# Graph layer: edge-message aggregation, block attention, MLP and LayerNorm

A Trainium2 kernel in raw Bass, and a series of changes to it. Each change is traced through the code, then its result is given.

The edges are handled as 512 pairs of 128-edge tiles: rows of `x` arrive by gathers on Pool into `k.xg` or row by row on SP and ACT into `k.rows`, `seed` on the vector engine adds a bias row into a PSUM bank, PE adds the edge product, and ACT applies Relu. Pool's stream is unrolled over the gathered pairs and the others over 264 turns, in which PE also sums messages per destination group, and attention heads and node blocks run at turns fixed by plan tables. `FETCHED` lists the pairs fetched row by row and `GATHERED` all others. Order between engines comes only from semaphores: `s_row` and `s_xg` for arrived rows, `s_seed` for consumed pairs, `s_prod` and `s_msg` for products and messages, `s_y`, `s_out` and `s_xn` for output units. If the `bad_i` flag is set, a general path recomputes the layer's output, with the attention output taken from `oT_dram`.

## The inputs

The reference program's inputs, by name, type and shape:

~~~text
x: float32 [8192, 256]
src: int32 [131072]
dst: int32 [131072]
edge_attr_64: float32 [131072, 64]
L0_gnn_w_e: float32 [64, 256]
L0_gnn_b_e: float32 [256]
L0_gnn_w1: float32 [256, 256]
L0_gnn_b1: float32 [256]
L0_gnn_w2: float32 [256, 256]
L0_gnn_b2: float32 [256]
L0_gnn_bn1_g: float32 [256]
L0_gnn_bn1_b: float32 [256]
L0_gnn_in_w: float32 [768, 256]
L0_gnn_in_b: float32 [768]
L0_gnn_out_w: float32 [256, 256]
L0_gnn_out_b: float32 [256]
L0_gnn_bn2_g: float32 [256]
L0_gnn_bn2_b: float32 [256]
L0_gnn_m_w1: float32 [256, 512]
L0_gnn_m_b1: float32 [512]
L0_gnn_m_w2: float32 [512, 256]
L0_gnn_m_b2: float32 [256]
L0_gnn_bn3_g: float32 [256]
L0_gnn_bn3_b: float32 [256]
~~~

## The kernel

This version passes the check below. Parts that the changes do not touch are left out, as marked.

~~~python
from contextlib import ExitStack
import concourse.bass as bass
from concourse import mybir
fp32 = mybir.dt.float32
i32 = mybir.dt.int32
ALU = mybir.AluOpType
ACT = mybir.ActivationFunctionType
AX = mybir.AxisListType
N, C, E, ED = 8192, 256, 131072, 64
H, NPG = 4, 32
DH = C // H
CC = C // 128
P = 128
TG = 8
GE = TG * P
NG = E // GE
PG = TG // 2
NP = NG * PG
IT = 32
GI = NG // IT
TI = GI * PG // 2
ND = NP // 2
NB = N // IT
NX = 7
NM = 8
NEA = 3
AHEAD = 3
SLACK = 1
BN_SCALE = 1.0 / (1.0 + 1e-5) ** 0.5
LN_EPS = 1e-5
PER = N // NG
SUB = 4
TS = TG // SUB
W = P // SUB
GW = 2 * NPG
FULL = 512
NJ = N // FULL
RB = FULL // P
V_INB, V_B1, V_B2, V_G1, V_A1, V_OB, V_G2, V_A2, V_MB1, V_MB2, V_G3, V_A3 = (
    0, 6, 8, 10, 12, 14, 16, 18, 20, 24, 26, 28)
NV = 30
NXT, NOT = 3, 2
ROWS, LOADED = 2 * P, 16
SP_ROWS, SP_TURNS, SP_LEAD = 8, 242, 9
ACT_ROWS, ACT_CYCLE, ACT_LEAD = 3, 83, 6
SCALE_TURN, FOLD_TURN, BIAS_TURN = 9, 11, 12
HEADS = {"q": (0, 1), "k": (2, 3), "sc": (4, 6), "soft": (5, 7), "v": (8, 9), "av": (11, 13)}
HEADS_EARLY = {"q": (0, 1), "k": (2, 3), "sc": (4, 5), "soft": (5, 6), "v": (7, 8), "av": (9, 10)}
def heads_base(J):
    return max(16 * J - 12, 12 * J)
BLOCKS = [(FULL * J, FULL) for J in range(12)] + [
    (6144 + 256 * n, 256) for n in range(6)] + [(7680 + 128 * n, 128) for n in range(4)]
NODES = {"w1": (0, 1), "B": (3, 5), "z": (4, 6), "m1": (7, 8, 9, 10), "m2": (11, 13),
         "T": (14, 15), "log": (15, 16), "y": (16, 17), "xn": (8, 9), "out": (17, 18)}
NODES_256 = {"w1": (0,), "B": (1,), "z": (2,), "m1": (2, 3), "m2": (4,), "T": (5,), "log": (6,),
             "y": (7,), "xn": (2,), "out": (8,)}
FIRST_256 = {12: 211, 13: 217, 14: 223, 15: 229, 16: 235, 17: 243}
# ... lines 58 to 61 left out
         "log": (255,), "y": (256,), "xn": (), "out": (257,)},
    20: {"w1": (254,), "B": (255,), "z": (256,), "m1": (256,), "m2": (257,), "T": (258,),
         "log": (259,), "y": (260,), "xn": (252,), "out": (261,)},
    21: {"w1": (256,), "B": (257,), "z": (258,), "m1": (258,), "m2": (259,), "T": (260,),
         "log": (260,), "y": (261,), "xn": (), "out": (262,)},
}
LASTB = 21
SUMS = {2 * n + 1: n for n in range(NG)}
TURNS = 264
CHUNKS = {"w1": CC, "B": CC, "m1": 2 * CC, "m2": CC}
def sp_turn(i):
    return 1 + i * SP_TURNS // (SP_ROWS * ROWS)
def act_turn(i):
    return 3 + i // ROWS * ACT_CYCLE + i % ROWS * (ACT_CYCLE - ACT_LEAD - 1) // ROWS
FETCHED = [2 * (sp_turn(ROWS * (n + 1) - 1) + SP_LEAD) + 1 for n in range(SP_ROWS)]
FETCHED += [2 * (act_turn(ROWS * (n + 1) - 1) + ACT_LEAD) for n in range(ACT_ROWS)]
GATHERED = [q for q in range(NP) if q not in FETCHED]
def uses(b, stage):
    w = BLOCKS[b][1]
    if stage == "T":
        return max(1, w // 256)
    return max(1, CHUNKS[stage] * w // FULL)
def before(b, stage):
    return sum(uses(n, stage) for n in range(b))
def chunks(b, stage, use):
    w = BLOCKS[b][1]
    per = CHUNKS[stage] // uses(b, stage)
    return [(per * use + n, slice(n * w, (n + 1) * w)) for n in range(per)]
def nodes_in(turn, stages):
    found = []
    for b in range(len(BLOCKS)):
        if b < 12:
            plan, base = NODES, 16 * b + 19
        elif b < 18:
            plan, base = NODES_256, FIRST_256[b]
        else:
            plan, base = NODES_128[b], 0
        found += [(b, s, n) for s in stages for n, at in enumerate(plan[s]) if base + at == turn]
    return found
def heads_in(turn, stages):
    found = []
    for J in range(NJ):
        plan = HEADS_EARLY if J < 3 else HEADS
        found += [(J, s, n) for s in stages for n, at in enumerate(plan[s])
                  if heads_base(J) + at == turn]
    return found
def covering(first, last):
    return max(b for b, (n0, w) in enumerate(BLOCKS) if n0 < last and n0 + w > first)
def stores_before(unit):
    return sum(2 if 256 * u >= 7680 else 1 for u in range(unit % 2, unit, 2))
class Kept:
    pass
def gnn_layer(nc, t, out):
    k = Kept()
    k.t, k.out = t, out
    k.sum_dram = nc.dram_tensor("sum_dram", (N, C), fp32, kind="Internal").ap()
    k.oT_dram = nc.dram_tensor("oT_dram", (IT, P, CC, NB), fp32, kind="Internal").ap()
    with ExitStack() as ctx:
        def sb(name, shape, dt=fp32):
            return ctx.enter_context(nc.sbuf_tensor(name, shape, dt))
        k.bank = [ctx.enter_context(nc.psum_tensor(f"bank{n}", [P, 512], fp32)) for n in range(8)]
# ... lines 123 to 130 left out
        k.c0, k.c3, k.mb1 = sb("c0", [P, CC]), sb("c3", [P, CC]), sb("mb1", [P, 4])
        k.fold = sb("fold", [P, CC])
        k.base_i, k.bad_i = sb("base_i", [P, P, SUB], i32), sb("bad_i", [P, 1], i32)
        k.lohi = sb("lohi", [P, 6, SUB])
        k.bad = sb("bad", [P, 1])
        k.srcs = sb("srcs", [P, NG * TG], i32)
        k.rel = sb("rel", [P, NG, TG])
        k.we = sb("we", [P, C])
        k.iwT, k.owT = sb("iwT", [P, CC, 3 * C]), sb("owT", [P, CC, C])
        k.w1, k.w2 = sb("w1", [P, CC, C]), sb("w2", [P, CC, C])
        k.m1, k.m2 = sb("m1", [P, CC, 2 * C]), sb("m2", [P, 4, C])
        k.xg = sb("xg", [P, NX, 2 * C])
        k.rows = sb("rows", [P, 3, 2 * C])
        k.of_rows = sb("of_rows", [P, -(-len(FETCHED) * ROWS // (P * LOADED)) * LOADED], i32)
        k.ea = sb("ea", [P, NEA, 4 * P])
        k.msg = sb("msg", [P, NM, 2 * C])
        k.onehot = sb("onehot", [P, 2, TG, W])
        k.agg = sb("agg", [P, C])
        k.be_rows = k.agg
        k.xT = sb("xT", [P, NXT, CC, FULL])
        k.qT = sb("qT", [P, CC, FULL])
        k.kbd = sb("kbd", [P, CC, FULL // GW, 2, GW])
        k.vn = k.qT[:, :, :].rearrange("p c (a n) -> p (c a) n", n=C)
        k.dif, k.probT = sb("dif", [P, RB, H, NPG]), sb("probT", [P, 2, 2 * H, P])
        k.ex = k.prob = k.dif
# ... lines 156 to 168 left out
def program(nc, k):
# ... lines 170 to 172 left out
    with ExitStack() as ctx:
        def sem(name):
            return ctx.enter_context(nc.semaphore(name))
        s_src, s_src2, s_dstg, s_dstp = (sem(f"s_{n}_loaded") for n in (
            "src", "src_rest", "dst_groups", "dst_tiles"))
        s_we, s_vec, s_in, s_ow, s_w1, s_w2, s_m1, s_m2, s_gam = (
            sem(f"s_{n}_loaded") for n in ("we", "vectors", "in_w", "out_w", "w1", "w2",
                                           "m1", "m2", "gammas"))
        s_ber, s_kbd = sem("s_be_rows_loaded"), sem("s_kbd_cleared")
        s_ident, s_set, s_own = sem("s_ident"), sem("s_banks_set"), sem("s_setup_chain")
        s_base, s_baseT = sem("s_base_made"), sem("s_base_spread")
        s_scaled, s_fold, s_c0, s_mc = (sem(n) for n in ("s_weights_scaled", "s_v_bias_folded",
                                                         "s_c0_made", "s_m1_c0"))
        s_bias, s_spread = sem("s_biases_made"), sem("s_base_copied")
        s_of_rows = sem("s_of_rows_loaded")
        s_row = [[sem(f"s_rows_{n}_{two}") for two in range(2)] for n in range(len(FETCHED))]
        s_ea = [sem(f"s_edge_attr_{n}") for n in range(NEA)]
        s_xg = [sem(f"s_gathered_{n}") for n in range(NX)]
        s_seed, s_prod, s_msg = (sem(n) for n in ("s_x_seeded", "s_ea_product", "s_msg_made"))
        s_seg, s_agg, s_aggT, s_added = (sem(n) for n in (
            "s_group_summed", "s_agg_copied", "s_agg_transposed", "s_agg_added"))
        s_oh, s_part = sem("s_onehot_made"), sem("s_window_added")
        s_pre = [sem(f"s_agg_preloaded_{n}") for n in range(2)]
        s_xT = [sem(f"s_xT_loaded_{n}") for n in range(NXT)]
        s_qk, s_qkc, s_v, s_vc = (sem(n) for n in ("s_q_k", "s_q_k_copied", "s_v", "s_v_copied"))
        s_sc, s_dif, s_exp, s_prob, s_soft = (sem(n) for n in (
            "s_scores", "s_scores_shifted", "s_exp", "s_probs", "s_softmax_chain"))
# ... lines 200 to 213 left out
        def cols(b):
            w = BLOCKS[b][1]
            at = 0 if w == FULL else b % 2 * 256
            return slice(at, at + w)
        def part(b):
            n0, w = BLOCKS[b]
            return n0 // FULL, slice(n0 % FULL, n0 % FULL + w)
        def rows(b, use):
            n0, w = BLOCKS[b]
            first = n0 % 256 // P
            return n0 // 256 + use, slice(first, first + min(w, 256) // P)
        def bank(b, stage):
            if b == LASTB:
                return EA[("w1", "B", "m1", "m2", "T").index(stage) % 4]
            return k.XA if b in (18, 20) else k.XN
        def row_buffer(n):
            return n % 2 if n < SP_ROWS else 2
        def load_rows(n, i, engine):
            at = (n % (P * LOADED // ROWS)) * (ROWS // LOADED) + i // LOADED
            col = n // (P * LOADED // ROWS) * LOADED
            _, of = nc.values_load_multi_w_load_instructions(
                k.of_rows[at:at + 1, col:col + LOADED], engines=(engine,), min_val=0, max_val=N - 1,
                skip_runtime_bounds_check_because="src holds numbers of rows of x")
            return of
        @block.sync
        def _(sp):
            of_row = [()]
            def fetch_row(n, i):
                if n == 0 and i == 0:
                    sp.wait_ge(s_of_rows, 16)
                if n >= 2 and i == 0:
                    sp.wait_ge(s_seed, FETCHED[n - 2] + 1)
                if i % LOADED == 0:
                    of_row[0] = load_rows(n, i, mybir.EngineType.SP)
                two, e = i // P, i % P
                sp.dma_start(k.rows[e:e + 1, row_buffer(n), two * C:(two + 1) * C],
                             t["x"][bass.ds(of_row[0][i % LOADED], 1), :]
                             ).then_inc(s_row[n][two], 16)
            def load_ea(n):
                if n >= NEA:
                    sp.wait_ge(s_prod, 2 * (n - NEA) + 2)
                sp.dma_start(ea[:, n % NEA, :], t["ea"][n, :, :]).then_inc(s_ea[n % NEA], 16)
            def load_xT(J):
                if J >= NXT:
                    last = covering((J - NXT) * FULL, (J - NXT + 1) * FULL)
                    sp.wait_ge(s_o, before(last + 1, "B"))
                for two in range(2):
                    sp.dma_start(k.xT[:, J % NXT, :, two * NB:(two + 1) * NB],
                                 t["xT"][2 * J + two, :, :, :]).then_inc(s_xT[J % NXT], 16)
            def preload(i):
                if i >= 2:
                    sp.wait_ge(s_pre[i % 2], 16 * (i // 2))
                sp.dma_start(aggT[:, :, i * NB:(i + 1) * NB],
                             t["xT"][i, :, :, :]).then_inc(s_pre[i % 2], 16)
            sp.dma_start(k.srcs[:, 0:8 * TG], t["srcs"][:, 0:8 * TG]).then_inc(s_src, 16)
            sp.dma_start(k.dst_g[:, :], t["dst_g"]).then_inc(s_dstg, 16)
            load_ea(0)
            sp.dma_start(k.of_rows[:, :], t["of_rows"]).then_inc(s_of_rows, 16)
            sp.dma_start(k.dst_p[:, :, :], t["dst_p"]).then_inc(s_dstp, 16)
            sp.dma_start(k.srcs[:, 8 * TG:], t["srcs"][:, 8 * TG:]).then_inc(s_src2, 16)
            load_ea(1)
            load_xT(0)
            for i in range(AHEAD):
                preload(i)
            for turn in range(TURNS):
                i, p = turn // TI, turn % TI
                if turn % 2 == 1 and turn // 2 + 2 < NG:
                    load_ea(turn // 2 + 2)
                if p == 3 and i + AHEAD < IT:
                    preload(i + AHEAD)
                if turn in (2, 12):
                    load_xT(1 if turn == 2 else 2)
                if turn % 16 == 13 and NXT <= (turn + 19) // 16 < NJ:
                    load_xT((turn + 19) // 16)
                for J, _, pair in heads_in(turn - 1, ("av",)):
                    sp.wait_ge(s_oc, 2 * J + pair + 1)
                    sp.dma_start(k.oT_dram[2 * J + pair, :, :, :],
                                 k.oT[:, J % NOT, :, pair * NB:(pair + 1) * NB]
                                 ).then_inc(s_ost[J % NOT], 16)
                for b, stage, use in nodes_in(turn, ("out", "xn")):
                    unit, sub = rows(b, use)
                    if stage == "out":
                        row = BLOCKS[b][0] + use * 256
                        count = (sub.stop - sub.start) * P
                        sp.wait_ge(s_y, before(b, "T") + use + 1)
                        sp.dma_start(k.out[row:row + count, :].rearrange("(b p) c -> p b c", p=P),
                                     k.y[:, unit % 2, sub, :]).then_inc(s_out[unit % 2], 16)
                    else:
                        if unit < 2:
                            sp.wait_ge(s_scaled, 1)
                        else:
                            sp.wait_ge(s_out[unit % 2], 16 * stores_before(unit))
                        sp.dma_start(k.xn[:, unit % 2, :, :], x_blocks[unit, :, :, :]
                                     ).then_inc(s_xn[unit % 2], 16)
                for row in range(SP_ROWS * ROWS):
                    if sp_turn(row) == turn:
                        fetch_row(row // ROWS, row % ROWS)
            def stored():
                for n in range(2):
                    sp.wait_ge(s_out[n], 16 * stores_before(IT + n))
                for n in range(NOT):
                    sp.wait_ge(s_ost[n], 16 * (IT // NOT))
            with sp.If(sp.value_load(k.bad_i[0:1, 0:1], min_val=0, max_val=1) > 0):
                stored()
                sp.sem_inc(s_go, 1)
                general_sync(nc, k, g, sp)
            stored()
        @block.gpsimd
        def _(pool):
# ... lines 323 to 331 left out
            for slot, q in enumerate(GATHERED):
# ... lines 333 to 336 left out
                if slot >= NX - 1 and slot % 2 == 0:
                    pool.wait_ge(s_seed, GATHERED[slot - NX + 1] + 1)
                for n in range(2):
                    at = 2 * q + n
                    pool.indirect_dma_start(
                        xg[:, slot % NX, n * C:(n + 1) * C], None,
                        t["x"],
                        bass.IndirectOffsetOnAxis(k.srcs[:, at:at + 1], 0)
                    ).then_inc(s_xg[slot % NX], 16)
            with pool.If(pool.value_load(k.bad_i[0:1, 0:1], min_val=0, max_val=1) > 0):
                pool.wait_ge(s_go, 1)
                general_pool(nc, k, g, pool)
        @block.scalar
        def _(act):
            nc.scalar.preload_act_table_set("natural_log_exp_and_others")
            act.dma_start(k.be_rows[:, :], t["be_rows"]).then_inc(s_ber, 16)
            act.dma_start(k.we[:, :], t["we"]).then_inc(s_we, 16)
            act.dma_start(vecT[:, :], t["vec"]).then_inc(s_vec, 16)
            act.dma_start(k.iwT[:, :, :], t["in_w"]).then_inc(s_in, 16)
            act.dma_start(k.gammas[:, :, :], t["gammas"]).then_inc(s_gam, 16)
            act.dma_start(k.owT[:, :, :], t["out_w"]).then_inc(s_ow, 16)
            act.dma_start(k.w1[:, :, :], t["w1"]).then_inc(s_w1, 16)
            act.dma_start(k.w2[:, :, :], t["w2"]).then_inc(s_w2, 16)
            act.dma_start(k.m1[:, :, :], t["m1"]).then_inc(s_m1, 16)
            act.dma_start(k.m2[:, :, :], t["m2"]).then_inc(s_m2, 16)
            of_row = [()]
            def fetch_row(n, i):
                if n == SP_ROWS and i == 0:
                    act.wait_ge(s_of_rows, 16)
                if n > SP_ROWS and i == 0:
                    act.wait_ge(s_seed, FETCHED[n - 1] + 1)
                if i % LOADED == 0:
                    of_row[0] = load_rows(n, i, mybir.EngineType.Activation)
                two, e = i // P, i % P
                act.dma_start(k.rows[e:e + 1, row_buffer(n), two * C:(two + 1) * C],
                              t["x"][bass.ds(of_row[0][i % LOADED], 1), :]
                              ).then_inc(s_row[n][two], 16)
            def message(q):
                act.wait_ge(s_prod, q // 2 + 1)
                nc.scalar.activation(msg[:, q % NM, :], EA[q % 4][:, :], ACT.Relu
                                     ).then_inc(s_msg, 1)
            def copy_agg(n):
                act.wait_ge(s_seg, n + 1)
                nc.scalar.copy(k.agg[:, :], G[:, 0:C]).then_inc(s_agg, 1)
            def attention(J, stage, n):
                X = k.XA
                if stage == "q":
                    if J == 0 and n == 0:
                        act.wait_ge(s_vec, 16)
# ... lines 386 to 407 left out
                if stage == "av":
                    act.wait_ge(s_av, 2 * J + n + 1)
                    if J >= NOT and n == 0:
                        act.wait_ge(s_ost[J % NOT], 32 * (J // NOT))
                    nc.scalar.copy(k.oT[:, J % NOT, :, n * NB:(n + 1) * NB],
                                   X[:, :].rearrange("p (c n) -> p c n", c=CC)).then_inc(s_oc, 1)
            def node(b, stage, use):
                at = cols(b)
                if stage == "w1":
                    act.wait_ge(s_p1, before(b, "w1") + use + 1)
                    for c, of in chunks(b, "w1", use):
                        ins = nc.scalar.activation(k.h1[:, c, at], bank(b, "w1")[:, of], ACT.Relu,
                                                   bias=vecT[:, V_B1 + c:V_B1 + c + 1])
                    ins.then_inc(s_h1, 1)
                if stage == "z":
                    act.wait_ge(s_o, before(b, "B") + use + 1)
                    if b == 0 and use == 0:
                        act.wait_ge(s_bias, 1)
                    for c, _ in chunks(b, "B", use):
                        ins = nc.scalar.activation(k.z[:, c, at], k.o[:, c, at], ACT.Identity,
                                                   bias=k.c3[:, c:c + 1], scale=s12[:, 4 + c:5 + c])
                    ins.then_inc(s_z, 1)
                if stage == "m1":
                    act.wait_ge(s_p3, before(b, "m1") + use + 1)
                    for c, of in chunks(b, "m1", use):
                        ins = nc.scalar.activation(k.h2[:, c, at], bank(b, "m1")[:, of], ACT.Relu,
                                                   bias=k.mb1[:, c:c + 1])
                    ins.then_inc(s_h2, 1)
                if stage == "log":
                    v = before(b, "T") + use
                    _, sub = rows(b, use)
                    act.wait_ge(s_mv, v + 1)
                    nc.scalar.activation(k.logv[:, v % 2, sub], k.mv[:, v % 2, sub, 1], ACT.Ln,
                                         bias=k.eps[:, 0:1]).then_inc(s_log, 1)
                    act.wait_ge(s_log, v + 1)
                    nc.scalar.activation(k.root[:, v % 2, sub], k.logv[:, v % 2, sub], ACT.Exp,
                                         scale=-0.5).then_inc(s_root, 1)
            for turn in range(TURNS):
                for q in (2 * turn, 2 * turn + 1):
                    if q < NP:
                        message(q)
                for J, stage, n in heads_in(turn, ("q", "k", "soft", "v", "av")):
                    attention(J, stage, n)
                for b, stage, use in nodes_in(turn, ("z", "w1", "m1", "log")):
                    node(b, stage, use)
                if turn in SUMS:
                    copy_agg(SUMS[turn])
                for row in range(ACT_ROWS * ROWS):
                    if act_turn(row) == turn:
                        fetch_row(SP_ROWS + row // ROWS, row % ROWS)
            with act.If(act.value_load(k.bad_i[0:1, 0:1], min_val=0, max_val=1) > 0):
                act.wait_ge(s_go, 1)
                general_scalar(nc, k, g, act)
        @block.vector
        def _(dve):
            made, soft = [0], [0]
            def step_of(ins):
                ins.then_inc(s_own, 1)
                made[0] += 1
            def settle():
                dve.wait_ge(s_own, made[0])
            def soft_of(ins):
                ins.then_inc(s_soft, 1)
                soft[0] += 1
            lo, hi, base, bad, span, off = (k.lohi[:, n, :] for n in range(6))
            even = k.even[:, 0:1].to_broadcast([P, SUB])
            X = k.XN
            dve.wait_ge(s_ident, 4)
            nc.vector.tensor_copy(KB[:, C:C + W], k.iota[:, :])
            nc.vector.memset(k.eps[:, :], LN_EPS)
            dve.wait_ge(s_ber, 16)
            step_of(nc.vector.tensor_copy(KB[:, 0:C], k.be_rows[:, :]))
            dve.wait_ge(s_dstg, 16)
            by_sub = k.dst_g[:, :].rearrange("p (s e) -> p s e", s=SUB)
            nc.vector.tensor_reduce(hi, by_sub, AX.X, ALU.max)
            step_of(nc.vector.tensor_reduce(lo, by_sub, AX.X, ALU.min))
            settle()
            step_of(nc.vector.tensor_scalar(base, lo, float(N - W), None, ALU.min))
            settle()
            nc.vector.tensor_tensor(span, hi, base, ALU.subtract)
            nc.vector.tensor_tensor(bad, lo, even, ALU.subtract)
            step_of(nc.vector.tensor_tensor(off, base, even, ALU.subtract))
            settle()
            nc.vector.tensor_scalar(span, span, float(W - 1), None, ALU.is_gt)
            nc.vector.tensor_scalar(bad, bad, float(-PER * SLACK), None, ALU.is_lt)
# ... lines 493 to 513 left out
            def weights(turn):
                if turn == SCALE_TURN:
# ... lines 516 to 519 left out
                    for n, (w, blocks) in enumerate(((k.w2, CC), (k.owT, CC), (k.m2, 4))):
                        ins = nc.vector.scalar_tensor_tensor(
                            w[:, :, :], w[:, :, :], BN_SCALE,
                            k.gammas[:, n:n + 1, :].to_broadcast([P, blocks, C]),
                            ALU.mult, ALU.mult)
                    ins.then_inc(s_scaled, 1)
                    dve.wait_ge(s_vec, 16)
                    for n, v in enumerate((V_G1, V_G2, V_G3)):
# ... lines 528 to 559 left out
            def seed(q):
                if q in FETCHED:
                    n = FETCHED.index(q)
                    pair = k.rows[:, row_buffer(n), :]
                    for two in range(2):
                        dve.wait_ge(s_row[n][two], 16 * P)
                else:
                    slot = GATHERED.index(q)
                    pair = xg[:, slot % NX, :]
                    dve.wait_ge(s_xg[slot % NX], 32 * (slot // NX + 1))
                if q == 0:
                    dve.wait_ge(s_set, 1)
                if q >= 4:
                    dve.wait_ge(s_msg, q - 3)
                nc.vector.tensor_tensor(
                    EA[q % 4][:, :].rearrange("p (a c) -> p a c", a=2),
                    pair.rearrange("p (a c) -> p a c", a=2),
                    KB[:, 0:C].unsqueeze(1).to_broadcast([P, 2, C]), ALU.add
                ).then_inc(s_seed, 1)
            def make_onehot(n):
                if n >= 2:
                    dve.wait_ge(s_seg, n - 1)
                nc.vector.tensor_tensor(
                    onehot[:, n % 2, :, :],
                    KB[:, C:C + W].unsqueeze(1).to_broadcast([P, TG, W]),
                    k.rel[:, n, :].unsqueeze(2).to_broadcast([P, TG, W]),
                    ALU.is_equal).then_inc(s_oh, 1)
            def add_agg(n):
# ... lines 588 to 600 left out
                for sub in range(SUB):
                    if sub:
                        dve.wait_ge(s_part, (SUB - 1) * n + sub)
                    window = aggT[:, :, bass.ds(at[sub], W)]
                    nc.vector.tensor_tensor(window, sums[:, :, sub * W:(sub + 1) * W], window,
                                            ALU.add
                                            ).then_inc(s_added if sub == SUB - 1 else s_part, 1)
            def attention(J, stage, n):
                quarter = [slice(m * NPG, (m + 1) * NPG) for m in range(P // NPG)]
# ... lines 610 to 640 left out
            def node(b, stage, use):
                at = cols(b)
                J, of_slab = part(b)
                if stage == "B":
                    dve.wait_ge(s_p2, before(b, "B") + use + 1)
                    for c, of in chunks(b, "B", use):
                        ins = nc.vector.scalar_tensor_tensor(
                            k.o[:, c, at], k.xT[:, J % NXT, c, of_slab], s12[:, 6 + c:7 + c],
                            bank(b, "B")[:, of], ALU.mult, ALU.add)
                    ins.then_inc(s_o, 1)
                if stage == "m2":
                    dve.wait_ge(s_p4, before(b, "m2") + use + 1)
                    if use == 0:
                        dve.wait_ge(s_z, before(b + 1, "B"))
                    for c, of in chunks(b, "m2", use):
                        ins = nc.vector.tensor_tensor(k.z[:, c, at], bank(b, "m2")[:, of],
                                                      k.z[:, c, at], ALU.add)
                    ins.then_inc(s_yT, 1)
                if stage not in ("T", "y"):
                    return
                unit, sub = rows(b, use)
                v, count = before(b, "T") + use, sub.stop - sub.start
                row = k.y[:, unit % 2, sub, :]
                stats, mv = k.stats[:, v % 2, sub, :], k.mv[:, v % 2, sub, :]
                if stage == "T":
                    dve.wait_ge(s_t, v + 1)
                    dve.wait_ge(s_xn[unit % 2], 16 * (unit // 2 + 1))
                    nc.vector.tensor_tensor(row, bank(b, "T")[:, 0:count * C].rearrange(
                        "p (b c) -> p b c", c=C), row, ALU.add).then_inc(s_r, 1)
                    dve.wait_ge(s_r, v + 1)
                    for n in range(count):
                        ins = nc.vector.bn_stats(stats[:, n, :], row[:, n, :])
                    ins.then_inc(s_st, 1)
                    dve.wait_ge(s_st, v + 1)
                    for n in range(count):
                        ins = nc.vector.bn_aggr(mv[:, n, :], stats[:, n, :])
                    ins.then_inc(s_mv, 1)
                if stage == "y":
                    root, fix, rstd = k.root[:, v % 2, sub], k.fix[:, sub], k.rstd[:, sub]
                    dve.wait_ge(s_root, v + 1)
                    nc.vector.scalar_tensor_tensor(fix, root, -0.5, root, ALU.mult, ALU.mult
                                                   ).then_inc(s_rs, 1)
                    dve.wait_ge(s_rs, 3 * v + 1)
                    nc.vector.scalar_tensor_tensor(fix, mv[:, :, 1], LN_EPS, fix, ALU.add, ALU.mult
                                                   ).then_inc(s_rs, 1)
                    dve.wait_ge(s_rs, 3 * v + 2)
                    nc.vector.scalar_tensor_tensor(rstd, fix, 1.5, root, ALU.add, ALU.mult
                                                   ).then_inc(s_rs, 1)
                    dve.wait_ge(s_rs, 3 * v + 3)
                    for n in range(count):
                        m = sub.start + n
                        ins = nc.vector.tensor_scalar(row[:, n, :], row[:, n, :], mv[:, n, 0:1],
                                                      k.rstd[:, m:m + 1], ALU.subtract, ALU.mult)
                    ins.then_inc(s_y, 1)
            seed(0)
            seed(1)
# ... lines 697 to 720 left out
        def _(pe):
            def product(to, blocks, stationary, moving, start=True, stop=True, skip=False):
                for c in range(blocks):
                    ins = nc.tensor.matmul(to, stationary(c), moving(c),
                                           start=start and c == 0, stop=stop and c == blocks - 1,
                                           skip_group_check=skip)
                return ins
            X = k.XN
# ... lines 729 to 742 left out
            def products(d):
                n, h = d // 2, d % 2
                if h == 0:
                    pe.wait_ge(s_ea[n % NEA], 16 * (n // NEA + 1))
                pe.wait_ge(s_seed, 2 * d + 2)
                for two in range(2):
                    for pair in range(2):
# ... lines 750 to 770 left out
            def transpose_agg(n):
                pe.wait_ge(s_agg, n + 1)
                for c in range(CC):
                    ins = nc.tensor.transpose(G[:, c * P:(c + 1) * P],
                                              k.agg[:, c * P:(c + 1) * P], ident[:, :])
                ins.then_inc(s_aggT, 1)
            def weights(turn):
                if turn == FOLD_TURN:
                    pe.wait_ge(s_scaled, 1)
                    pe.wait_ge(s_vec, 16)
                    pe.wait_ge(s_spread, 1)
# ... lines 782 to 794 left out
            def attention(J, stage, n):
                xT, XA = k.xT[:, J % NXT, :, :], k.XA
                if stage in ("q", "k"):
                    m = n if stage == "q" else 2 + n
                    if m == 0:
                        if J == 0:
                            pe.wait_ge(s_in, 16)
                        else:
                            pe.wait_ge(s_oc, 2 * J)
                        pe.wait_ge(s_xT[J % NXT], 32 * (J // NXT + 1))
                    else:
# ... lines 806 to 835 left out
                if stage == "av":
                    if n == 0:
                        pe.wait_ge(s_vc, 2 * J + 2)
                    else:
                        pe.wait_ge(s_oc, 2 * J + 1)
                    pe.wait_ge(s_prob, 2 * J + n + 1)
                    for b in range(2):
# ... lines 843 to 849 left out
            def node(b, stage, use):
# ... lines 851 to 853 left out
                if stage == "w1":
                    if use:
                        pe.wait_ge(s_h1, before(b, "w1") + use)
                    else:
                        if b == 0:
                            pe.wait_ge(s_w1, 16)
                            pe.wait_ge(s_bias, 1)
                        elif b < 18:
                            pe.wait_ge(s_r, before(b, "T"))
                        elif b == 18:
                            pe.wait_ge(s_oc, 2 * NJ)
                        elif b < LASTB:
                            pe.wait_ge(s_r, before(b - 1, "T"))
                        pe.wait_ge(s_added, min((n0 + w) // PER + SLACK, NG))
                    for c, of in chunks(b, "w1", use):
# ... lines 869 to 871 left out
                if stage == "B":
                    early = b == LASTB
                    if use:
                        pe.wait_ge(s_o, before(b, "B") + use)
                    else:
                        pe.wait_ge(s_oc, (n0 + w + NB - 1) // NB)
                    if early:
                        for c, of in chunks(b, "B", use):
# ... lines 880 to 882 left out
                    if not use:
                        pe.wait_ge(s_h1, before(b + 1, "w1"))
                    for c, of in chunks(b, "B", use):
                        if not early:
# ... lines 887 to 891 left out
                if stage == "m1":
                    if use:
                        pe.wait_ge(s_h2, before(b, "m1") + use)
                    else:
                        pe.wait_ge(s_o, before(b + 1, "B"))
                    for c, of in chunks(b, "m1", use):
                        ins = product(to[:, of], CC, lambda a: k.m1[:, a, c * P:(c + 1) * P],
                                      lambda a: k.o[:, a, at])
                    ins.then_inc(s_p3, 1)
                if stage == "m2":
                    if use:
                        pe.wait_ge(s_yT, before(b, "m2") + use)
                    else:
                        pe.wait_ge(s_h2, before(b + 1, "m1"))
                    for c, of in chunks(b, "m2", use):
                        ins = product(to[:, of], 4, lambda a: k.m2[:, a, c * P:(c + 1) * P],
                                      lambda a: k.h2[:, a, at])
                    ins.then_inc(s_p4, 1)
                if stage == "T":
                    if use:
                        pe.wait_ge(s_r, before(b, "T") + use)
                    else:
                        pe.wait_ge(s_yT, before(b + 1, "m2"))
                    for n in range(min(w, 256) // P):
                        row = at.start + use * 256 + n * P
# ... lines 917 to 935 left out
class General:
    TILES, BLOCKS = E // P, N // P
# ... lines 938 to 953 left out
    def buffers(k):
        b = Kept()
        rows = k.xg
        b.rows_x, b.rows_s, b.msg = rows[:, 0, 0:C], rows[:, 0, C:2 * C], rows[:, 1, 0:C]
        b.block_rows, b.we = rows[:, 1, C:2 * C], rows[:, 2, 0:C]
        b.same, b.same_low = rows[:, 2, C:C + P], rows[:, 2, C + P:C + 2 * P]
        b.below, b.feat, b.featT = rows[:, 3, 0:P], rows[:, 3, P:P + ED], rows[:, 3, 2 * P:3 * P]
        b.dst_f, b.to_f, b.earlier = (rows[:, 4, n:n + 1] for n in range(3))
        b.src_i, b.dst_i, b.to_i = (k.dst_g[:, n:n + 1] for n in range(3))
        return b
def general_sync(nc, k, g, sp):
# ... lines 965 to 972 left out
    with sp.Fori(0, g.TILES) as n:
        sp.wait_ge(g.free, n + 1)
        for to, of in ((b.src_i, t["src"]), (b.dst_i, t["dst"])):
            sp.dma_start(to, of[bass.ds(n * P, P)].rearrange("(p a) -> p a", a=1)
                         ).then_inc(g.load, 16)
        sp.dma_start(b.feat, t["edge_attr"][bass.ds(n * P, P), :]).then_inc(g.load, 16)
    sp.wait_ge(g.store, 16 * g.TILES)
    with sp.Fori(0, g.BLOCKS) as n:
        sp.wait_ge(g.placed, n + 1)
        sp.dma_start(b.block_rows, k.sum_dram[bass.ds(n * P, P), :]).then_inc(g.block, 16)
    x_blocks = t["x"].rearrange("(i b p) c -> i p b c", b=2, p=P)
    out_blocks = k.out.rearrange("(i b p) c -> i p b c", b=2, p=P)
# ... lines 985 to 996 left out
def general_pool(nc, k, g, pool):
# ... lines 998 to 1004 left out
    with pool.Fori(0, g.TILES) as n:
        pool.wait_ge(g.load, 48 * n + 48)
        pool.sem_inc(g.turn, 1)
        pool.indirect_dma_start(b.rows_x, None, t["x"],
                                bass.IndirectOffsetOnAxis(b.src_i, 0)).then_inc(g.x, 16)
        pool.indirect_dma_start(b.rows_s, None, k.sum_dram[:, :],
                                bass.IndirectOffsetOnAxis(b.dst_i, 0)).then_inc(g.rows, 16)
        pool.wait_ge(g.new, n + 1)
        pool.sem_inc(g.turn, 1)
# ... lines 1014 to 1018 left out
def general_scalar(nc, k, g, act):
    b, X = General.buffers(k), k.X
    with act.Fori(0, g.TILES) as n:
        act.wait_ge(g.T, n + 1)
        nc.scalar.copy(b.featT[0:ED, :], k.bank[0][0:ED, 0:P]).then_inc(g.featT, 1)
    with act.Fori(0, IT) as j:
        act.wait_ge(g.p1, j + 1)
        for c in range(CC):
            ins = nc.scalar.activation(k.h1[:, c, 0:NB], X[2][:, c * NB:(c + 1) * NB], ACT.Relu,
                                       bias=k.vecT[:, V_B1 + c:V_B1 + c + 1])
        ins.then_inc(g.h1, 1)
        act.wait_ge(g.o, j + 1)
        for c in range(CC):
            ins = nc.scalar.activation(k.z[:, c, 0:NB], k.o[:, c, 0:NB], ACT.Identity,
                                       bias=k.c3[:, c:c + 1], scale=k.s12[:, 4 + c:5 + c])
        ins.then_inc(g.z, 1)
        act.wait_ge(g.p3, j + 1)
        for c in range(4):
            ins = nc.scalar.activation(k.h2[:, c, 0:NB], X[c // 2][:, c % 2 * NB:(c % 2 + 1) * NB],
                                       ACT.Relu, bias=k.mb1[:, c:c + 1])
        ins.then_inc(g.h2, 1)
        act.wait_ge(g.norm, 6 * j + 3)
        nc.scalar.activation(k.logv[:, 0, :], k.mv[:, 0, :, 1], ACT.Ln, bias=k.eps[:, 0:1]
                             ).then_inc(g.log, 1)
        act.wait_ge(g.log, j + 1)
        nc.scalar.activation(k.root[:, 0, :], k.logv[:, 0, :], ACT.Exp, scale=-0.5).then_inc(g.root, 1)
def general_vector(nc, k, g, dve):
# ... lines 1046 to 1050 left out
    with dve.Fori(0, g.TILES) as n:
# ... lines 1052 to 1058 left out
        dve.wait_ge(g.chain, 4 * n + 1)
        nc.vector.tensor_tensor(b.same_low, b.same, b.below, ALU.mult).then_inc(g.chain, 1)
        dve.wait_ge(g.chain, 4 * n + 2)
        nc.vector.tensor_reduce(b.earlier, b.same_low, AX.X, ALU.max).then_inc(g.chain, 1)
# ... lines 1063 to 1070 left out
        dve.wait_ge(g.msg, 2 * n + 1)
        nc.vector.tensor_scalar(b.msg, b.msg, 0.0, None, ALU.max).then_inc(g.msg, 1)
        dve.wait_ge(g.sum, n + 1)
        dve.wait_ge(g.rows, 16 * n + 16)
        nc.vector.tensor_tensor(b.rows_s, bank[3][:, 0:C], b.rows_s, ALU.add).then_inc(g.new, 1)
    dve.sem_inc(g.placed, 1)
# ... lines 1077 to 1082 left out
    with dve.Fori(0, IT) as j:
# ... lines 1084 to 1106 left out
        nc.vector.scalar_tensor_tensor(k.fix[:, :], k.root[:, 0, :], -0.5, k.root[:, 0, :], ALU.mult,
                                       ALU.mult).then_inc(g.norm, 1)
        dve.wait_ge(g.norm, 6 * j + 4)
        nc.vector.scalar_tensor_tensor(k.fix[:, :], var, LN_EPS, k.fix[:, :], ALU.add, ALU.mult
# ... lines 1111 to 1139 left out
    def product(to, blocks, stationary, moving, start=True, stop=True):
        for c in range(blocks):
            ins = nc.tensor.matmul(to, stationary(c), moving(c), start=start and c == 0,
                                   stop=stop and c == blocks - 1)
        return ins
# ... lines 1145 to 1179 left out
def kernel(**inputs):
# ... lines 1181 to 1184 left out
    def w(name):
        return np.asarray(inputs["L0_gnn_" + name])
    def by_row(a):
        return a.reshape(-1, P, a.shape[-1]).transpose(1, 0, 2)
# ... lines 1189 to 1211 left out
    for name, a in laid.items():
        a = np.ascontiguousarray(a)
        arrays[f"in_{name}_dram"] = a
        t[name] = nc.dram_tensor(f"in_{name}_dram", a.shape, _mybir.dt.from_np(a.dtype),
                                 kind="ExternalInput").ap()
    out = nc.dram_tensor("out_0_dram", (N, C), fp32, kind="ExternalOutput").ap()
# ... lines 1218 to 1221 left out
~~~

## The check

Each version is built for the chip and then run in the instruction-level simulator with its race detector on. The run must end, and the outputs must be finite and agree with the reference within bounds. A version can fail by a data race (a PSUM bank conflict among them), a semaphore race, a deadlock, NaN or inf, wrong values, a read of memory that it has not written, or a refusal by the build. The simulator fills memory that was never written with NaN and refuses most reads of bytes that still belong to an earlier tile.

## Change 1, to the kernel above

~~~diff
--- before.py
+++ after.py
@@ -3,6 +3,7 @@
 from concourse import mybir
 fp32 = mybir.dt.float32
 i32 = mybir.dt.int32
+u8 = mybir.dt.uint8
 ALU = mybir.AluOpType
 ACT = mybir.ActivationFunctionType
 AX = mybir.AxisListType
@@ -41,8 +42,8 @@
 NV = 30
 NXT, NOT = 3, 2
 ROWS, LOADED = 2 * P, 16
-SP_ROWS, SP_TURNS, SP_LEAD = 8, 242, 9
-ACT_ROWS, ACT_CYCLE, ACT_LEAD = 3, 83, 6
+SP_ROWS, SP_TURNS, SP_LEAD = 9, 242, 9
+ACT_ROWS, ACT_CYCLE, ACT_LEAD = 5, 50, 6
 SCALE_TURN, FOLD_TURN, BIAS_TURN = 9, 11, 12
 HEADS = {"q": (0, 1), "k": (2, 3), "sc": (4, 6), "soft": (5, 7), "v": (8, 9), "av": (11, 13)}
 HEADS_EARLY = {"q": (0, 1), "k": (2, 3), "sc": (4, 5), "soft": (5, 6), "v": (7, 8), "av": (9, 10)}
@@ -184,7 +185,7 @@
         s_scaled, s_fold, s_c0, s_mc = (sem(n) for n in ("s_weights_scaled", "s_v_bias_folded",
                                                          "s_c0_made", "s_m1_c0"))
         s_bias, s_spread = sem("s_biases_made"), sem("s_base_copied")
-        s_of_rows = sem("s_of_rows_loaded")
+        s_of_rows, s_row_at = sem("s_of_rows_loaded"), sem("s_row_addresses")
         s_row = [[sem(f"s_rows_{n}_{two}") for two in range(2)] for n in range(len(FETCHED))]
         s_ea = [sem(f"s_edge_attr_{n}") for n in range(NEA)]
         s_xg = [sem(f"s_gathered_{n}") for n in range(NX)]
@@ -226,13 +227,16 @@
             if b == LASTB:
                 return EA[("w1", "B", "m1", "m2", "T").index(stage) % 4]
             return k.XA if b in (18, 20) else k.XN
+        x_bytes = t["x"].rearrange("(a n) c -> a (n c)", a=1).bitcast(u8)
+        row_bytes = k.rows[:, :, :].bitcast(u8)
         def row_buffer(n):
             return n % 2 if n < SP_ROWS else 2
         def load_rows(n, i, engine):
             at = (n % (P * LOADED // ROWS)) * (ROWS // LOADED) + i // LOADED
             col = n // (P * LOADED // ROWS) * LOADED
             _, of = nc.values_load_multi_w_load_instructions(
-                k.of_rows[at:at + 1, col:col + LOADED], engines=(engine,), min_val=0, max_val=N - 1,
+                k.of_rows[at:at + 1, col:col + LOADED], engines=(engine,), min_val=0,
+                max_val=(N - 1) * 4 * C,
                 skip_runtime_bounds_check_because="src holds numbers of rows of x")
             return of
         @block.sync
@@ -240,14 +244,14 @@
             of_row = [()]
             def fetch_row(n, i):
                 if n == 0 and i == 0:
-                    sp.wait_ge(s_of_rows, 16)
+                    sp.wait_ge(s_row_at, 1)
                 if n >= 2 and i == 0:
                     sp.wait_ge(s_seed, FETCHED[n - 2] + 1)
                 if i % LOADED == 0:
                     of_row[0] = load_rows(n, i, mybir.EngineType.SP)
                 two, e = i // P, i % P
-                sp.dma_start(k.rows[e:e + 1, row_buffer(n), two * C:(two + 1) * C],
-                             t["x"][bass.ds(of_row[0][i % LOADED], 1), :]
+                sp.dma_start(row_bytes[e:e + 1, row_buffer(n), two * 4 * C:(two + 1) * 4 * C],
+                             x_bytes[0:1, bass.ds(of_row[0][i % LOADED], 4 * C)]
                              ).then_inc(s_row[n][two], 16)
             def load_ea(n):
                 if n >= NEA:
@@ -368,8 +372,8 @@
                 if i % LOADED == 0:
                     of_row[0] = load_rows(n, i, mybir.EngineType.Activation)
                 two, e = i // P, i % P
-                act.dma_start(k.rows[e:e + 1, row_buffer(n), two * C:(two + 1) * C],
-                              t["x"][bass.ds(of_row[0][i % LOADED], 1), :]
+                act.dma_start(row_bytes[e:e + 1, row_buffer(n), two * 4 * C:(two + 1) * 4 * C],
+                              x_bytes[0:1, bass.ds(of_row[0][i % LOADED], 4 * C)]
                               ).then_inc(s_row[n][two], 16)
             def message(q):
                 act.wait_ge(s_prod, q // 2 + 1)
@@ -477,6 +481,9 @@
             nc.vector.memset(k.eps[:, :], LN_EPS)
             dve.wait_ge(s_ber, 16)
             step_of(nc.vector.tensor_copy(KB[:, 0:C], k.be_rows[:, :]))
+            dve.wait_ge(s_of_rows, 16)
+            nc.vector.tensor_scalar(k.of_rows[:, :], k.of_rows[:, :], float(4 * C), None, ALU.mult
+                                    ).then_inc(s_row_at, 1)
             dve.wait_ge(s_dstg, 16)
             by_sub = k.dst_g[:, :].rearrange("p (s e) -> p s e", s=SUB)
             nc.vector.tensor_reduce(hi, by_sub, AX.X, ALU.max)
~~~

The change fetches rows of `x` through byte views, has the vector engine multiply `k.of_rows` in place into byte offsets, and raises the fetched pairs to nine on SP and five on ACT. Two things are to be checked: whether every `load_rows` on both queues reads `k.of_rows` only after that multiply has landed, and whether `FETCHED` under the new counts keeps its pairs distinct and matched to `k.rows` reuse.

The multiply waits for `s_of_rows` at 16 and increments `s_row_at` on completion. SP's first load stands behind `sp.wait_ge(s_row_at, 1)`. ACT keeps `act.wait_ge(s_of_rows, 16)`, but `act_turn(0)` is 3, and messages 0 to 7 precede that fetch, each behind `act.wait_ge(s_prod, q // 2 + 1)`. With `copy_agg(0)`, `copy_agg(1)` and the `q` and `k` stages of J = 0, more instructions precede it than ScalarE's queue can hold, which is 8 deep by the Trainium skill's page Advanced Engine Details and Errata, so message 0 at least has passed its wait. PE reaches its products only past `pe.wait_ge(s_seed, 2 * d + 2)`, and `seed(0)` follows the multiply in DVE's stream with several `settle()` waits between. The Trainium skill's PSUM page calls the VectorE queue strict FIFO. Both queues therefore load products, and the largest, 8191 * 1024 = 8,387,584, is below 2^24 and so exact; its 1024 bytes end exactly at the end of `x_bytes`.

SP's pairs are 73, 127, 181, 235, 289, 343, 397, 451 and 503, all odd; ACT's are 102, 202, 302, 402 and 502, all even. They are distinct and below 512. SP alternates buffers 0 and 1 and waits for `FETCHED[n - 2] + 1`; ACT owns buffer 2 and waits for `FETCHED[n - 1] + 1`. Each wait names the buffer's last reader, so no row is overwritten early.

Verdict: it passes the check.

Result: the version passed the check.

## Change 2, to the kernel above

~~~diff
--- before.py
+++ after.py
@@ -3,6 +3,7 @@
 from concourse import mybir
 fp32 = mybir.dt.float32
 i32 = mybir.dt.int32
+u8 = mybir.dt.uint8
 ALU = mybir.AluOpType
 ACT = mybir.ActivationFunctionType
 AX = mybir.AxisListType
@@ -226,6 +227,7 @@
             if b == LASTB:
                 return EA[("w1", "B", "m1", "m2", "T").index(stage) % 4]
             return k.XA if b in (18, 20) else k.XN
+        x_bytes = t["x"].rearrange("(a n) c -> a (n c)", a=1).bitcast(u8)
         def row_buffer(n):
             return n % 2 if n < SP_ROWS else 2
         def load_rows(n, i, engine):
@@ -246,8 +248,8 @@
                 if i % LOADED == 0:
                     of_row[0] = load_rows(n, i, mybir.EngineType.SP)
                 two, e = i // P, i % P
-                sp.dma_start(k.rows[e:e + 1, row_buffer(n), two * C:(two + 1) * C],
-                             t["x"][bass.ds(of_row[0][i % LOADED], 1), :]
+                sp.dma_start(k.rows[e:e + 1, row_buffer(n), two * C:(two + 1) * C].bitcast(u8),
+                             x_bytes[0:1, bass.ds(of_row[0][i % LOADED], 4 * C)]
                              ).then_inc(s_row[n][two], 16)
             def load_ea(n):
                 if n >= NEA:
@@ -368,8 +370,8 @@
                 if i % LOADED == 0:
                     of_row[0] = load_rows(n, i, mybir.EngineType.Activation)
                 two, e = i // P, i % P
-                act.dma_start(k.rows[e:e + 1, row_buffer(n), two * C:(two + 1) * C],
-                              t["x"][bass.ds(of_row[0][i % LOADED], 1), :]
+                act.dma_start(k.rows[e:e + 1, row_buffer(n), two * C:(two + 1) * C].bitcast(u8),
+                              x_bytes[0:1, bass.ds(of_row[0][i % LOADED], 4 * C)]
                               ).then_inc(s_row[n][two], 16)
             def message(q):
                 act.wait_ge(s_prod, q // 2 + 1)
~~~

The change makes both `fetch_row` functions copy bytes, from a flat `x_bytes` view of `x` into a byte view of the same part of `k.rows`. Two things are to be checked: whether the byte view of `k.rows` covers exactly the part that `seed` reads, and whether the value in `of_row` is the start of the wanted row counted in elements of `x_bytes`.

The destination is `k.rows[e:e + 1, row_buffer(n), two * C:(two + 1) * C].bitcast(u8)`: 256 fp32 elements, hence 1024 bytes, on partition `e`. With `e` from 0 to 127 and `two` 0 and 1, the 256 copies fill the whole `k.rows[:, row_buffer(n), :]` that `seed` reads, and `4 * C` is also 1024. The destination is covered exactly.

On the source side `x_bytes` is one row of 8192 * 1024 = 8,388,608 one-byte elements. `load_rows` declares `max_val=N - 1`, and the kernel before the diff used the value as `t["x"][bass.ds(..., 1), :]`, so it is a row number r from 0 to 8191. Now it counts bytes: the copy takes bytes r to r + 1023, where row r starts at 1024 * r. Every fetch falls in the first nine rows of `x`.

For r not divisible by 4, each element of `k.rows` is pieced together from two neighbouring floats, so mantissa bytes land in the exponent field. One exponent pattern in 256 is all ones, and a pair holds 65,536 elements, so `seed` takes NaN from `k.rows`.

Verdict: it produces NaN or inf.

Result: the version produced NaN or inf.

~~~text
NonfiniteError: rows has 150 nan elements, 0.2288818359375%
~~~

## Change 3, to the kernel above

~~~diff
--- before.py
+++ after.py
@@ -3,6 +3,7 @@
 from concourse import mybir
 fp32 = mybir.dt.float32
 i32 = mybir.dt.int32
+u8 = mybir.dt.uint8
 ALU = mybir.AluOpType
 ACT = mybir.ActivationFunctionType
 AX = mybir.AxisListType
@@ -41,8 +42,8 @@
 NV = 30
 NXT, NOT = 3, 2
 ROWS, LOADED = 2 * P, 16
-SP_ROWS, SP_TURNS, SP_LEAD = 8, 242, 9
-ACT_ROWS, ACT_CYCLE, ACT_LEAD = 3, 83, 6
+SP_ROWS, SP_TURNS, SP_LEAD = 9, 242, 9
+ACT_ROWS, ACT_CYCLE, ACT_LEAD = 5, 50, 6
 SCALE_TURN, FOLD_TURN, BIAS_TURN = 9, 11, 12
 HEADS = {"q": (0, 1), "k": (2, 3), "sc": (4, 6), "soft": (5, 7), "v": (8, 9), "av": (11, 13)}
 HEADS_EARLY = {"q": (0, 1), "k": (2, 3), "sc": (4, 5), "soft": (5, 6), "v": (7, 8), "av": (9, 10)}
@@ -226,6 +227,7 @@
             if b == LASTB:
                 return EA[("w1", "B", "m1", "m2", "T").index(stage) % 4]
             return k.XA if b in (18, 20) else k.XN
+        x_bytes = t["x"].rearrange("(a n) c -> a (n c)", a=1).bitcast(u8)
         def row_buffer(n):
             return n % 2 if n < SP_ROWS else 2
         def load_rows(n, i, engine):
@@ -246,8 +248,8 @@
                 if i % LOADED == 0:
                     of_row[0] = load_rows(n, i, mybir.EngineType.SP)
                 two, e = i // P, i % P
-                sp.dma_start(k.rows[e:e + 1, row_buffer(n), two * C:(two + 1) * C],
-                             t["x"][bass.ds(of_row[0][i % LOADED], 1), :]
+                sp.dma_start(k.rows[e:e + 1, row_buffer(n), two * C:(two + 1) * C].bitcast(u8),
+                             x_bytes[0:1, bass.ds(of_row[0][i % LOADED], 4 * C)]
                              ).then_inc(s_row[n][two], 16)
             def load_ea(n):
                 if n >= NEA:
@@ -368,8 +370,8 @@
                 if i % LOADED == 0:
                     of_row[0] = load_rows(n, i, mybir.EngineType.Activation)
                 two, e = i // P, i % P
-                act.dma_start(k.rows[e:e + 1, row_buffer(n), two * C:(two + 1) * C],
-                              t["x"][bass.ds(of_row[0][i % LOADED], 1), :]
+                act.dma_start(k.rows[e:e + 1, row_buffer(n), two * C:(two + 1) * C].bitcast(u8),
+                              x_bytes[0:1, bass.ds(of_row[0][i % LOADED], 4 * C)]
                               ).then_inc(s_row[n][two], 16)
             def message(q):
                 act.wait_ge(s_prod, q // 2 + 1)
~~~

The change fetches rows of `x` as bytes through `x_bytes`, and raises the pairs fetched row by row to nine on SP and five on ACT. Two things are to be checked: whether the numbers loaded from `k.of_rows` address the wanted rows in units of `x_bytes`, and whether the longer `FETCHED` stays free of repeats and consistent with `row_buffer` and its `s_seed` waits.

`x_bytes` flattens `x` to 8,388,608 one-byte elements, and row r begins at element 1024 * r. In the lines printed, `k.of_rows` is written only by `sp.dma_start(k.of_rows[:, :], t["of_rows"])`, and `load_rows` still declares `max_val=N - 1`, the range of row numbers. `bass.ds(of_row[0][i % LOADED], 4 * C)` thus starts at byte r, and even r = 8191 ends at byte 9214, inside the ninth row. When r is not a multiple of 4, a copied fp32 joins bytes of two neighbours, and mantissa bits fill most of its exponent. About one exponent in 256 is then all ones, in 65,536 elements per pair, which puts NaN into `k.rows`.

The longer list does no harm. SP's nine pairs run from 73 to 503 and are odd; ACT's are 102, 202, 302, 402 and 502. `row_buffer` gives SP buffers 0 and 1, with a wait for `FETCHED[n - 2] + 1`, and ACT buffer 2, with a wait for `FETCHED[n - 1] + 1`, so each refill follows its last `seed`.

Pair 73 is the first that `seed` takes from these misaddressed bytes, and its values are not finite.

Verdict: it produces NaN or inf.

Result: the version produced NaN or inf.

~~~text
NonfiniteError: rows has 148 nan elements, 0.225830078125%
~~~

## Change 4, to the kernel above

~~~diff
--- before.py
+++ after.py
@@ -21,7 +21,7 @@
 TI = GI * PG // 2
 ND = NP // 2
 NB = N // IT
-NX = 7
+NX = 8
 NM = 8
 NEA = 3
 AHEAD = 3
@@ -42,7 +42,6 @@
 NXT, NOT = 3, 2
 ROWS, LOADED = 2 * P, 16
 SP_ROWS, SP_TURNS, SP_LEAD = 8, 242, 9
-ACT_ROWS, ACT_CYCLE, ACT_LEAD = 3, 83, 6
 SCALE_TURN, FOLD_TURN, BIAS_TURN = 9, 11, 12
 HEADS = {"q": (0, 1), "k": (2, 3), "sc": (4, 6), "soft": (5, 7), "v": (8, 9), "av": (11, 13)}
 HEADS_EARLY = {"q": (0, 1), "k": (2, 3), "sc": (4, 5), "soft": (5, 6), "v": (7, 8), "av": (9, 10)}
@@ -71,10 +70,7 @@
 CHUNKS = {"w1": CC, "B": CC, "m1": 2 * CC, "m2": CC}
 def sp_turn(i):
     return 1 + i * SP_TURNS // (SP_ROWS * ROWS)
-def act_turn(i):
-    return 3 + i // ROWS * ACT_CYCLE + i % ROWS * (ACT_CYCLE - ACT_LEAD - 1) // ROWS
 FETCHED = [2 * (sp_turn(ROWS * (n + 1) - 1) + SP_LEAD) + 1 for n in range(SP_ROWS)]
-FETCHED += [2 * (act_turn(ROWS * (n + 1) - 1) + ACT_LEAD) for n in range(ACT_ROWS)]
 GATHERED = [q for q in range(NP) if q not in FETCHED]
 def uses(b, stage):
     w = BLOCKS[b][1]
@@ -140,7 +136,7 @@
         k.w1, k.w2 = sb("w1", [P, CC, C]), sb("w2", [P, CC, C])
         k.m1, k.m2 = sb("m1", [P, CC, 2 * C]), sb("m2", [P, 4, C])
         k.xg = sb("xg", [P, NX, 2 * C])
-        k.rows = sb("rows", [P, 3, 2 * C])
+        k.rows = sb("rows", [P, 2, 2 * C])
         k.of_rows = sb("of_rows", [P, -(-len(FETCHED) * ROWS // (P * LOADED)) * LOADED], i32)
         k.ea = sb("ea", [P, NEA, 4 * P])
         k.msg = sb("msg", [P, NM, 2 * C])
@@ -285,26 +281,14 @@
                     load_xT(1 if turn == 2 else 2)
                 if turn % 16 == 13 and NXT <= (turn + 19) // 16 < NJ:
                     load_xT((turn + 19) // 16)
-                for J, _, pair in heads_in(turn - 1, ("av",)):
-                    sp.wait_ge(s_oc, 2 * J + pair + 1)
-                    sp.dma_start(k.oT_dram[2 * J + pair, :, :, :],
-                                 k.oT[:, J % NOT, :, pair * NB:(pair + 1) * NB]
-                                 ).then_inc(s_ost[J % NOT], 16)
-                for b, stage, use in nodes_in(turn, ("out", "xn")):
+                for b, stage, use in nodes_in(turn, ("xn",)):
                     unit, sub = rows(b, use)
-                    if stage == "out":
-                        row = BLOCKS[b][0] + use * 256
-                        count = (sub.stop - sub.start) * P
-                        sp.wait_ge(s_y, before(b, "T") + use + 1)
-                        sp.dma_start(k.out[row:row + count, :].rearrange("(b p) c -> p b c", p=P),
-                                     k.y[:, unit % 2, sub, :]).then_inc(s_out[unit % 2], 16)
+                    if unit < 2:
+                        sp.wait_ge(s_scaled, 1)
                     else:
-                        if unit < 2:
-                            sp.wait_ge(s_scaled, 1)
-                        else:
-                            sp.wait_ge(s_out[unit % 2], 16 * stores_before(unit))
-                        sp.dma_start(k.xn[:, unit % 2, :, :], x_blocks[unit, :, :, :]
-                                     ).then_inc(s_xn[unit % 2], 16)
+                        sp.wait_ge(s_out[unit % 2], 16 * stores_before(unit))
+                    sp.dma_start(k.xn[:, unit % 2, :, :], x_blocks[unit, :, :, :]
+                                 ).then_inc(s_xn[unit % 2], 16)
                 for row in range(SP_ROWS * ROWS):
                     if sp_turn(row) == turn:
                         fetch_row(row // ROWS, row % ROWS)
@@ -359,18 +343,6 @@
             act.dma_start(k.w2[:, :, :], t["w2"]).then_inc(s_w2, 16)
             act.dma_start(k.m1[:, :, :], t["m1"]).then_inc(s_m1, 16)
             act.dma_start(k.m2[:, :, :], t["m2"]).then_inc(s_m2, 16)
-            of_row = [()]
-            def fetch_row(n, i):
-                if n == SP_ROWS and i == 0:
-                    act.wait_ge(s_of_rows, 16)
-                if n > SP_ROWS and i == 0:
-                    act.wait_ge(s_seed, FETCHED[n - 1] + 1)
-                if i % LOADED == 0:
-                    of_row[0] = load_rows(n, i, mybir.EngineType.Activation)
-                two, e = i // P, i % P
-                act.dma_start(k.rows[e:e + 1, row_buffer(n), two * C:(two + 1) * C],
-                              t["x"][bass.ds(of_row[0][i % LOADED], 1), :]
-                              ).then_inc(s_row[n][two], 16)
             def message(q):
                 act.wait_ge(s_prod, q // 2 + 1)
                 nc.scalar.activation(msg[:, q % NM, :], EA[q % 4][:, :], ACT.Relu
@@ -452,9 +424,19 @@
                     node(b, stage, use)
                 if turn in SUMS:
                     copy_agg(SUMS[turn])
-                for row in range(ACT_ROWS * ROWS):
-                    if act_turn(row) == turn:
-                        fetch_row(SP_ROWS + row // ROWS, row % ROWS)
+                for J, _, pair in heads_in(turn - 1, ("av",)):
+                    act.wait_ge(s_oc, 2 * J + pair + 1)
+                    act.dma_start(k.oT_dram[2 * J + pair, :, :, :],
+                                  k.oT[:, J % NOT, :, pair * NB:(pair + 1) * NB]
+                                  ).then_inc(s_ost[J % NOT], 16)
+                for b, _, use in nodes_in(turn, ("out",)):
+                    unit, sub = rows(b, use)
+                    row = BLOCKS[b][0] + use * 256
+                    act.wait_ge(s_y, before(b, "T") + use + 1)
+                    act.dma_start(
+                        k.out[row:row + (sub.stop - sub.start) * P, :].rearrange(
+                            "(b p) c -> p b c", p=P),
+                        k.y[:, unit % 2, sub, :]).then_inc(s_out[unit % 2], 16)
             with act.If(act.value_load(k.bad_i[0:1, 0:1], min_val=0, max_val=1) > 0):
                 act.wait_ge(s_go, 1)
                 general_scalar(nc, k, g, act)
~~~

The change drops ACT's row fetches, moves one buffer from `k.rows` to `k.xg` with `NX` at 8, and moves the `oT_dram` and `out` stores from SP to ACT. Two things are to be checked: whether the gather loop's `s_seed` wait covers each `xg` slot before its reuse, and whether ACT's `s_y` waits and SP's `s_out` waits form no cycle.

`FETCHED` keeps SP's eight odd pairs, 81 to 503, so `GATHERED` has 504 and only buffers 0 and 1 of `k.rows` are named. Slot s fills `xg` buffer s % 8, last used by s - 8. At even s from 8 on, Pool waits for `GATHERED[s - 7] + 1`, and `s_seed` rises once per pair in order. That one wait covers s - 8 for slot s and s - 7 for slot s + 1. Slots 0 to 7 are first uses, so every reuse follows its reader.

ACT's `out` wait needs DVE's `y`, which needs `s_root` from ACT's own `log`; block 0 has `log` at turns 34 and 35 and `out` at 36 and 37. DVE's `T` needs SP's `xn`, which for unit u waits on stores through unit u - 2. Unit 2's `xn` stands at turn 43 and its `log` at 50, both after unit 0's `out` at 36; unit 24's stand at 213 and 217, after unit 22's at 212. SP issued both before the diff and did not stall, so every `xn` already stood behind the stores it waits for, and the chain runs forward in turns. The `oT` stores wait on ACT's copy of the turn before, and `s_ost` gates the reuse of `k.oT`, so nothing circles.

Verdict: it passes the check.

Result: the version passed the check.

## Change 5, on top of change 1

~~~diff
--- before.py
+++ after.py
@@ -235,8 +235,7 @@
             at = (n % (P * LOADED // ROWS)) * (ROWS // LOADED) + i // LOADED
             col = n // (P * LOADED // ROWS) * LOADED
             _, of = nc.values_load_multi_w_load_instructions(
-                k.of_rows[at:at + 1, col:col + LOADED], engines=(engine,), min_val=0,
-                max_val=(N - 1) * 4 * C,
+                k.of_rows[at:at + 1, col:col + LOADED], engines=(engine,), min_val=0, max_val=N - 1,
                 skip_runtime_bounds_check_because="src holds numbers of rows of x")
             return of
         @block.sync
@@ -366,7 +365,7 @@
             of_row = [()]
             def fetch_row(n, i):
                 if n == SP_ROWS and i == 0:
-                    act.wait_ge(s_of_rows, 16)
+                    act.wait_ge(s_row_at, 1)
                 if n > SP_ROWS and i == 0:
                     act.wait_ge(s_seed, FETCHED[n - 1] + 1)
                 if i % LOADED == 0:
~~~

The change makes ACT's first `fetch_row` wait on `s_row_at` instead of `s_of_rows`, and sets `max_val` in `load_rows` back to `N - 1`. Two things are to be checked: whether both queues load from `k.of_rows` only after the vector engine's multiply has completed, and whether the range declared in `load_rows` is acceptable for the byte offsets it loads and the `x_bytes` slice built on them.

One writer changes `k.of_rows` after its load: the `tensor_scalar` on DVE, which waits `dve.wait_ge(s_of_rows, 16)` and carries `.then_inc(s_row_at, 1)`. The Trainium skill's PSUM page states that an increment attached to an engine instruction fires on its completion. SP's first fetch waits `sp.wait_ge(s_row_at, 1)`, and ACT's now waits `act.wait_ge(s_row_at, 1)`; waiting does not consume the count, so one increment serves both. The load that DVE needs is issued by SP ahead of its turn loop, so SP's wait in turn 1 does not hold back its own producer. Later loads follow in the same two streams, and all of them read finished offsets.

The declared range is 0 to 8191, while the offsets reach 8191 * 1024 = 8,387,584. The call carries `skip_runtime_bounds_check_because`, so the loaded value is not tested against `max_val` when it runs. For the build, 8191 + 1024 = 9215 lies inside the 8,388,608 elements of `x_bytes`. The true largest slice ends at 8,387,584 + 1024 = 8,388,608, exactly the end, so each copy stays within `x` and takes the wanted row.

Verdict: it passes the check.

Result: the version passed the check.
